# A change to a kernel

A Trainium2 kernel in raw Bass for eight cores. Each change is traced through the code before it is run; then its result is given, and at the end why.

## The inputs

From the reference program:

~~~python
kernel_name = 'mk_seq_preln_d1_jaxref_1024_6810e4'
def setup_inputs(seed: int = 0):
    np.random.seed(seed)
    _w = jnp.asarray
    def _L0_attn_setup():
        import jax, jax.numpy as jnp
        import numpy as np
        D_MODEL = 1024
        N_HEAD = 16
        HEAD_DIM = D_MODEL // N_HEAD
        LN_EPS = 1e-05
        def _split_heads(y, B, T):
            return y.reshape(B, T, N_HEAD, HEAD_DIM).transpose(1, 0, 2, 3)
        def _layernorm(y, gamma, beta):
            mu = jnp.mean(y, axis=-1, keepdims=True)
            var = jnp.mean(jnp.square(y - mu), axis=-1, keepdims=True)
            return (y - mu) * jax.lax.rsqrt(var + LN_EPS) * gamma + beta
        key = jax.random.key(seed)
        ks = jax.random.split(key, 8)
        B, T = (2, 2048)
        s = 1.0 / np.sqrt(D_MODEL)
        x = jax.random.normal(ks[0], (B, T, D_MODEL), dtype=jnp.float32)
        Wq = jax.random.uniform(ks[1], (D_MODEL, D_MODEL), jnp.float32, -s, s)
        Wk = jax.random.uniform(ks[2], (D_MODEL, D_MODEL), jnp.float32, -s, s)
        Wv = jax.random.uniform(ks[3], (D_MODEL, D_MODEL), jnp.float32, -s, s)
        Wg = jax.random.uniform(ks[4], (D_MODEL, D_MODEL), jnp.float32, -s, s)
        Wo = jax.random.uniform(ks[5], (D_MODEL, D_MODEL), jnp.float32, -s, s)
        gamma = jnp.ones((D_MODEL,), jnp.float32)
        beta = jnp.zeros((D_MODEL,), jnp.float32)
        return {'x': x, 'Wq': Wq, 'Wk': Wk, 'Wv': Wv, 'Wg': Wg, 'Wo': Wo, 'gamma': gamma, 'beta': beta}
    _L0_attn_in = _L0_attn_setup()
    def _L0_ffn_setup():
        import jax, jax.numpy as jnp
        import numpy as np
        DIM = 1024
        HIDDEN = 3072
        SCALE = 1.0 / 127.0
        def _dequant(w_int, dtype):
            return w_int.astype(dtype) * jnp.asarray(SCALE, dtype)
        key = jax.random.key(seed)
        k_x, k_g, k_u, k_d = jax.random.split(key, 4)
        x = jax.random.normal(k_x, (4, 2048, DIM), dtype=jnp.float32)
        w_gate = jax.random.randint(k_g, (HIDDEN, DIM), -127, 128, dtype=jnp.int32)
        w_up = jax.random.randint(k_u, (HIDDEN, DIM), -127, 128, dtype=jnp.int32)
        w_down = jax.random.randint(k_d, (DIM, HIDDEN), -127, 128, dtype=jnp.int32)
        return {'x': x, 'w_gate': w_gate, 'w_up': w_up, 'w_down': w_down}
    _L0_ffn_in = _L0_ffn_setup()
    _d = {
        "L0_attn_x": _L0_attn_in["x"],
        "L0_attn_Wq": _L0_attn_in["Wq"],
        "L0_attn_Wk": _L0_attn_in["Wk"],
        "L0_attn_Wv": _L0_attn_in["Wv"],
        "L0_attn_Wg": _L0_attn_in["Wg"],
        "L0_attn_Wo": _L0_attn_in["Wo"],
        "L0_attn_gamma": _L0_attn_in["gamma"],
        "L0_attn_beta": _L0_attn_in["beta"],
        "L0_ffn_w_gate": _L0_ffn_in["w_gate"],
        "L0_ffn_w_up": _L0_ffn_in["w_up"],
        "L0_ffn_w_down": _L0_ffn_in["w_down"],
    }
    _x0 = _d["L0_attn_x"]
    _d["L0_attn_x"] = jax.random.normal(jax.random.fold_in(jax.random.key(seed), 1), (1, 16384, 1024), dtype=_x0.dtype)
    del _x0
    return _d
~~~

## The kernel

This version passes the check below. Parts that the changes do not touch are left out, as marked.

~~~python
import numpy as np
import concourse.bass as bass
import concourse.mybir as mybir
from concourse.bass_utils import run_bass_kernel_spmd
F32 = mybir.dt.float32
BF16 = mybir.dt.bfloat16
I32 = mybir.dt.int32
AF = mybir.ActivationFunctionType
ALU = mybir.AluOpType
NCORES = 8
D = 1024
C = 64
TILE = 128
T_OWN = 2048
WU = 256
T_ALL = T_OWN + WU
HID = 3072
NHC = HID // TILE
SCL = 1.0 / 127.0
EPS = 1e-5
NW = 18
NT = [2, 4, 4, 4, 4]
TB = [0, 2, 6, 10, 14]
NG = 5
V_RING = 7
NS = 6
NKT = 4
F_EARLY = 4
def group_of(w):
    return 0 if w < 2 else 1 + (w - 2) // 4
def place(w):
    return w if w < 2 else (w - 2) % 4
# ... lines 33 to 47 left out
def hidden_order():
    early = [(hc, t4) for t4 in range(3) for hc in range(F_EARLY)]
    late = [(hc, 3) for hc in range(F_EARLY)]
    rest = [(hc, t4) for hc in range(F_EARLY, NHC) for t4 in range(4)]
    return early, late, rest
def order():
    out = []
    tiles = ("G", "V", "K", "Q", "F", "KT")
    def take(queue, n):
        got = []
        while queue and n:
            got.append(queue.pop(0))
            n -= got[-1][0] in tiles
        while queue and queue[0][0] not in tiles and not n:
            got.append(queue.pop(0))
        return got
# ... lines 64 to 67 left out
    for hf in range(2):
# ... lines 69 to 96 left out
    early, late, last = hidden_order()
    for g in range(1, NG):
        if g + 1 < NG:
# ... lines 100 to 102 left out
                for n in range(8):
                    queue.insert(i + 1 + 2 * n, ("x2t", n))
                i = queue.index(("V", NW - 3, 0))
                for n in (8, 9):
                    queue.insert(i + 2 * (n - 8), ("x2t", n))
                queue[i:i] = [("wgu", hc) for hc in range(F_EARLY)]
            counts = [(2, 1, 2, 1, 2)] * 4
        else:
            queue = [("F", hc, t4, k) for hc, t4 in early for k in "gu"]
            counts = [(2, 1, 0, 1, 1), (2, 1, 0, 1, 1), (1, 1, 0, 1, 1), (1, 1, 0, 1, 1)]
        for i in range(4):
            w = TB[g] + i
            n = counts[i]
            out.append(("A", w))
            out += take(queue, n[0])
            out.append(("B", w))
# ... lines 119 to 146 left out
    def __init__(self, sem):
        self.n = {}
        self.last = (sem, 0)
    def saw(self, sem):
        self.n[sem.name] = self.n.get(sem.name, 0) + 1
        self.last = (sem, self.n[sem.name])
def build_program():
    nc = bass.Bass("TRN2", target_bir_lowering=False)
    xs = nc.dram_tensor("xs", [T_ALL, D], F32, kind="ExternalInput")
    wqT = nc.dram_tensor("wqT", [D, D], F32, kind="ExternalInput")
    wkT = nc.dram_tensor("wkT", [D, D], F32, kind="ExternalInput")
    wvT = nc.dram_tensor("wvT", [D, D], F32, kind="ExternalInput")
    wgT = nc.dram_tensor("wgT", [D, D], F32, kind="ExternalInput")
    woT = nc.dram_tensor("woT", [D, D], F32, kind="ExternalInput")
    gamT = nc.dram_tensor("gamT", [TILE, 8], F32, kind="ExternalInput")
    betT = nc.dram_tensor("betT", [TILE, 8], F32, kind="ExternalInput")
    wgi = nc.dram_tensor("wgi", [D, HID], I32, kind="ExternalInput")
    wui = nc.dram_tensor("wui", [D, HID], I32, kind="ExternalInput")
    wdi = nc.dram_tensor("wdi", [HID, D], I32, kind="ExternalInput")
    out = nc.dram_tensor("out", [T_OWN, D], F32, kind="ExternalOutput")
    x2d = nc.dram_tensor("x2d", [T_OWN, D], F32)
    a2d = nc.dram_tensor("a2d", [10 * TILE, D], BF16)
    tri = np.triu(np.ones((C, C), np.float32))
    maskt = nc.inline_tensor(np.tile(tri, (2, 8)), "mask_rep")
# ... lines 171 to 173 left out
    KB = 1024
    BASE = 16512
    def at(name, cols, dtype, kb):
        return nc.alloc_sbuf_tensor_at(name, [TILE, cols], dtype, offset=int(BASE + kb * KB))
# ... lines 178 to 183 left out
    s_q = [at(f"s_q{i}", 4096, BF16, 96 + 8 * i) for i in range(2)]
# ... lines 185 to 187 left out
    s_km = [at(f"s_km{i}", D, BF16, 146 + 2 * i) for i in range(2)]
    s_x = [at(f"s_x{i}", D, F32, 150 + 4 * i) for i in range(2)]
    s_xn = [at(f"s_xn{i}", D, BF16, 158 + 2 * i) for i in range(2)]
    s_e = [at(f"s_e{i}", 512, F32, 162 + 2 * i) for i in range(2)]
    s_S = [at(f"s_S{i}", 512, BF16, 166 + i) for i in range(4)]
    s_P = [at(f"s_P{i}", D, BF16, 170 + 2 * i) for i in range(2)]
    s_y = [at(f"s_y{i}", D, BF16, 174 + 2 * i) for i in range(2)]
    s_sq = at("s_sq", D, BF16, 178)
    s_h = [at(f"s_h{i}", 512, BF16, 180 + i) for i in range(3)]
    s_ht = at("s_ht", 512, F32, 183)
    s_xr = [at(f"s_xr{i}", D, F32, 185 + 4 * i) for i in range(2)]
    s_a2 = [at(f"s_a2{i}", D, BF16, 193 + 2 * i) for i in range(2)]
    s_mask = at("s_mask", 512, BF16, 197)
    s_bw = at("s_bw", D, BF16, 198)
# ... lines 202 to 204 left out
    c_one = s_c[:, 2 * TILE:2 * TILE + 1]
    s_eps = at("s_eps", 1, F32, 202)
    s_gam = at("s_gam", 8, F32, 201)
    s_bet = at("s_bet", 8, F32, 201.0625)
    s_st = [at(f"s_st{i}", 32, F32, 201.125 + 0.125 * i) for i in range(6)]
# ... lines 210 to 212 left out
    s_x2T = at("s_x2T", 16 * D, BF16, 0)
    s_wgu = [at(f"s_wgu{i}", 2048, BF16, 32 + 4 * i) for i in range(4)]
    s_hff = [at(f"s_hff{i}", 2048, BF16, 48 + 4 * i) for i in range(NHC)]
    s_wd = at("s_wd", NHC * D, BF16, 144)
    s_x2 = [at(f"s_x2{i}", D, F32, 192 + 4 * i) for i in range(2)]
    s_act = [at(f"s_act{i}", 512, F32, 203 + 2 * i) for i in range(2)]
    p_ring = [nc.alloc_psum_tensor(f"p_r{i}", [TILE, 512], F32) for i in range(3)]
    p_b = [nc.alloc_psum_tensor(f"p_b{i}", [TILE, 512], F32) for i in range(2)]
    p_s = [nc.alloc_psum_tensor(f"p_s{i}", [TILE, 512], F32) for i in range(2)]
    p_m = nc.alloc_psum_tensor("p_m", [TILE, 512], F32)
    S = nc.alloc_semaphore
    w_in = {n: S(f"w_{n}") for n in ("wg0", "wg1", "wk", "wv", "wq", "wo", "sq", "c")}
    x_in = [S(f"x_in{i}") for i in range(NS)]
    xt_in = [S(f"xt_in{i}") for i in range(8)]
    kt_in = [S(f"kt_in{i}") for i in range(2)]
    xr_in = [S(f"xr_in{i}") for i in range(2)]
    x2_out = [S(f"x2_out{i}") for i in range(2)]
    a2_out = [S(f"a2_out{i}") for i in range(2)]
    x2t_in = [S(f"x2t_in{i}") for i in range(8)]
    wgu_in = [S(f"wgu_in{i}") for i in range(4)]
    wd_in = S("wd_in")
    rs_in = [S(f"rs_in{i}") for i in range(2)]
    o_out = [S(f"o_out{i}") for i in range(2)]
    pe_g, pe_l, pe_v, pe_k, pe_q = S("pe_g"), S("pe_l"), S("pe_v"), S("pe_k"), S("pe_q")
    pe_wo, pe_qk, pe_st, pe_y = S("pe_wo"), S("pe_qk"), S("pe_st"), S("pe_y")
    pe_t, pe_kt = S("pe_t"), S("pe_kt")
    pe_ys, pe_o, pe_f, pe_d = S("pe_ys"), S("pe_o"), S("pe_f"), S("pe_d")
    a_e, a_S, a_E, a_v, a_sq, a_si = S("a_e"), S("a_S"), S("a_E"), S("a_v"), S("a_sq"), S("a_si")
    a_r1 = S("a_r1")
    a_xn, a_a2, a_m, a_ry = S("a_xn"), S("a_a2"), S("a_m"), S("a_ry")
    v_m, v_s1, v_k, v_q, v_ec = S("v_m"), S("v_s1"), S("v_k"), S("v_q"), S("v_ec")
    v_bw, v_wo, v_mask, v_add, v_h, v_y = S("v_bw"), S("v_wo"), S("v_mask"), S("v_add"), S("v_h"), S("v_y")
    v_xn, v_t, v_km = S("v_xn"), S("v_t"), S("v_km")
    v_ys, v_o, v_s2, v_hff, v_res = S("v_ys"), S("v_o"), S("v_s2"), S("v_hff"), S("v_res")
    g_vs, g_xb, g_gb = S("g_vs"), S("g_xb"), S("g_gb")
    steps = order()
    RING = {"T": 1, "KT": 1, "G": 1, "L": 1, "V": 1, "K": 1, "Q": 1, "F": 1, "D": 1, "C": 2, "wo": 4}
    p_ring = p_ring + p_b + p_s
    bank = {}
    n_ring = 0
    n_banks = 7
    for st in steps:
        if st == ("A", 0):
            n_ring, n_banks = 0, 3
        for i in range(RING.get(st[0], 0)):
            if st[0] == "wo" and i >= 2:
                bank[(*st, i)] = 1 + i
            else:
                bank[(*st, i)] = n_ring % n_banks
                n_ring += 1
    f_at = {}
    for st in steps:
        if st[0] == "F" and st[3] == "g":
            f_at[st[1:3]] = len(f_at)
    n_of = {}
    for st in steps:
# ... lines 269 to 272 left out
    def decays(g):
        return 1 + max(n_of[(TB[g] + i, hf)] for i in range(NT[g]) for hf in range(2))
    def real(w):
        return w - 2
    def turned(w):
        g, wl = group_of(w), place(w)
        return xt_in[4 * (g % 2) + wl], 16 * (g // 2)
    def rows_of(w):
        if w < NS:
            return s_xs[w], x_in[w], 16
        return s_x[w % 2], x_in[w % 2], 16 * ((w - NS) // 2 + 2)
    def attention_over(e):
        e.wait_ge(pe_o, 32)
        e.wait_ge(a_a2, 16)
        e.wait_ge(x2_out[0], 16 * 8)
        e.wait_ge(x2_out[1], 16 * 8)
        for i in range(4, 8):
            e.wait_ge(x2t_in[i], 16 * 2)
    def tensor_program(t):
        busy = [None] * 7
        def ring(key):
            b = bank[key]
            if busy[b] is not None:
                t.wait_ge(*busy[b])
            return b
        for st in steps:
            kind = st[0]
            if kind == "T":
# ... lines 301 to 305 left out
                for q in range(4):
                    mm = t.matmul(p_ring[b][:, TILE * q:TILE * (q + 1)],
                                  s_xn[w % 2][:, 512 * hf + TILE * q:512 * hf + TILE * (q + 1)],
                                  c_id, start=True, stop=True)
                mm.then_inc(pe_t, 1)
                busy[b] = (v_t, 2 * w + hf + 1)
            elif kind == "KT":
# ... lines 313 to 316 left out
                for q in range(4):
                    at_k = 1024 * wl + 512 * hf + TILE * q
                    mm = t.matmul(p_ring[b][:, TILE * q:TILE * (q + 1)], s_k[g % 2][:, at_k:at_k + TILE],
                                  c_id, start=True, stop=True)
                mm.then_inc(pe_kt, 1)
                busy[b] = (v_km, 2 * w + hf + 1)
            elif kind == "G":
# ... lines 324 to 358 left out
            elif kind in ("K", "Q"):
# ... lines 360 to 369 left out
                if kind == "K":
                    mm.then_inc(pe_k, 1)
                    busy[b] = (v_k, 8 * g + p + 1)
                else:
                    mm.then_inc(pe_q, 1)
                    busy[b] = (v_q, 8 * (g - 1) + p + 1)
            elif kind == "wo":
                t.wait_ge(w_in["wo"], 16)
                t.wait_ge(g_gb, 2)
                for i in range(4):
# ... lines 380 to 382 left out
                    for j in range(8):
                        mm = t.matmul(p_ring[b][:], lhs[:, TILE * j:TILE * (j + 1)],
                                      s_wo[:, D * j + 512 * hf:D * j + 512 * (hf + 1)],
                                      start=(j == 0), stop=(j == 7))
                    mm.then_inc(pe_wo, 1)
                    busy[b] = (v_bw, i + 1) if i < 2 else (v_wo, 14 + i - 1)
            elif kind == "A":
                w = st[1]
                g, wl, r = group_of(w), place(w), w - 2
                if w >= 2:
                    t.wait_ge(v_k, 8 * (g + 1))
                    t.wait_ge(v_q, 8 * g)
                    for par in range(2):
                        if r:
                            t.wait_ge(a_sq, 2 * (r - 1) + par + 1)
                            t.wait_ge(v_y, 2 * (r - 1) + par + 1)
                        else:
                            t.wait_ge(*busy[3 + par])
                        for h in range(16):
                            hp, p = h % 2, h // 2
                            rows = slice(64 * hp, 64 * (hp + 1))
                            at_c = 512 * p + TILE * wl + C * par
                            at_k = 1024 * wl + TILE * p + C * par
                            mm = t.matmul(p_b[par][rows, C * p:C * (p + 1)],
                                          s_k[g % 2][rows, at_k:at_k + C],
                                          s_q[g % 2][rows, at_c:at_c + C], start=True, stop=True)
                        mm.then_inc(pe_qk, 1)
                if w < NKT:
                    t.wait_ge(v_km, 2 * (w + 1))
                else:
                    t.wait_ge(kt_in[w % 2], 16 * (w // 2 - NKT // 2 + 1))
                t.wait_ge(a_v, 2 * (w + 1))
                for par in range(2):
                    if w:
                        t.wait_ge(v_add, 2 * (w - 1) + par + 1)
                    elif busy[5 + par] is not None:
                        t.wait_ge(*busy[5 + par])
                    rows = slice(C * par, C * (par + 1))
                    for h in range(16):
                        hp, p = h % 2, h // 2
                        mm = t.matmul(p_s[par][64 * hp:64 * (hp + 1), C * p:C * (p + 1)],
                                      s_km[w % 2][rows, 64 * h:64 * (h + 1)],
                                      s_V[w % V_RING][rows, 64 * h:64 * (h + 1)], start=True, stop=True)
                    mm.then_inc(pe_st, 1)
            elif kind == "B":
                w = st[1]
                g, wl, r = group_of(w), place(w), w - 2
                t.wait_ge(g_vs, 2 * (r + 1))
                for par in range(2):
                    t.wait_ge(v_mask, 2 * r + par + 1)
                    t.wait_ge(v_h, 2 * w + par)
                    s_hc = s_h[(2 * w + par) % 3]
                    for h in range(16):
                        hp, p = h % 2, h // 2
                        rows = slice(64 * hp, 64 * (hp + 1))
                        out_ap = p_b[par][rows, C * p:C * (p + 1)]
                        s_v = s_V[w % V_RING] if hp == par else s_VS[w % 2]
                        t.matmul(out_ap, s_v[rows, 64 * h:64 * (h + 1)],
                                 s_P[w % 2][rows, 512 * par + C * p:512 * par + C * (p + 1)],
                                 start=True, stop=False)
                        at_c = 512 * p + TILE * wl + C * par
                        mm = t.matmul(out_ap, s_hc[rows, 64 * p:64 * (p + 1)],
                                      s_q[g % 2][rows, at_c:at_c + C], start=False, stop=True)
                    mm.then_inc(pe_y, 1)
            elif kind == "C":
                w = st[1]
                r = w - 2
                t.wait_ge(v_y, 2 * (r + 1))
                if r >= 8:
                    t.wait_ge(v_ys, r - 7)
                c0 = 2 * (r % 8)
                for j in range(8):
                    t.matmul(p_m[:, c0:c0 + 1], s_y[w % 2][:, TILE * j:TILE * (j + 1)], c_one,
                             start=(j == 0), stop=(j == 7))
                t.wait_ge(a_sq, 2 * (r + 1))
                for j in range(8):
                    mm = t.matmul(p_m[:, c0 + 1:c0 + 2], s_sq[:, TILE * j:TILE * (j + 1)], c_one,
                                  start=(j == 0), stop=(j == 7))
                mm.then_inc(pe_ys, 1)
                if r == 0:
                    t.wait_ge(v_wo, 16)
                for hf in range(2):
                    b = ring((*st, hf))
                    for j in range(8):
                        mm = t.matmul(p_ring[b][:], s_y[w % 2][:, TILE * j:TILE * (j + 1)],
                                      s_wo[:, D * j + 512 * hf:D * j + 512 * (hf + 1)],
                                      start=(j == 0), stop=(j == 7))
                    mm.then_inc(pe_o, 1)
                    busy[b] = (v_o, 2 * r + hf + 1)
            elif kind == "F":
                hc, t4, what = st[1:]
# ... lines 474 to 481 left out
                for j in range(8):
                    mm = t.matmul(p_ring[b][:], s_wgu[hc % 4][:, at_w + TILE * j:at_w + TILE * (j + 1)],
                                  s_x2T[:, 4096 * t4 + 512 * j:4096 * t4 + 512 * (j + 1)],
                                  start=(j == 0), stop=(j == 7))
                mm.then_inc(pe_f, 1)
                busy[b] = (a_si, i + 1) if what == "g" else (v_hff, i + 1)
            elif kind == "D":
# ... lines 489 to 493 left out
                for hc in range(NHC):
                    mm = t.matmul(p_ring[b][:], s_hff[hc][:, TILE * ts:TILE * (ts + 1)],
                                  s_wd[:, D * hc + 512 * hf:D * hc + 512 * (hf + 1)],
                                  start=(hc == 0), stop=(hc == NHC - 1))
                mm.then_inc(pe_d, 1)
                busy[b] = (v_res, 2 * ts + hf + 1)
    def vector_program(v):
        own = Own(v_m)
        def moments(src, st, sem):
            for hf in range(2):
                v.bn_stats(st[:, 6 * hf:6 * hf + 6], src[:, 512 * hf:512 * (hf + 1)]).then_inc(v_m, 1)
                own.saw(v_m)
            v.wait_ge(*own.last)
            v.bn_aggr(st[:, 12:14], st[:, 0:12]).then_inc(v_m, 1)
            own.saw(v_m)
            v.wait_ge(*own.last)
            v.tensor_scalar(st[:, 15:16], st[:, 12:13], -1.0, None, ALU.mult).then_inc(sem, 1)
            own.saw(sem)
# ... lines 512 to 515 left out
        for st in steps:
# ... lines 517 to 584 left out
            elif kind == "wm":
                j = st[1]
                for hf in range(2):
                    v.wait_ge(pe_wo, 3 + hf)
                    part = s_wo[:, D * j + 512 * hf:D * j + 512 * (hf + 1)]
                    v.scalar_tensor_tensor(part, part, s_gam[:, j:j + 1], p_ring[bank[("wo", 2 + hf)]][:],
                                           ALU.mult, ALU.subtract).then_inc(v_wo, 1)
                    own.saw(v_wo)
            elif kind == "A":
                w = st[1]
                g, wl, r = group_of(w), place(w), w - 2
                if w >= 2:
                    for par in range(2):
                        v.wait_ge(pe_qk, 2 * r + par + 1)
                        v.tensor_tensor(s_P[w % 2][:, 512 * par:512 * (par + 1)], p_b[par][:],
                                        s_mask[:], ALU.mult).then_inc(v_mask, 1)
                        own.saw(v_mask)
                for par in range(2):
                    ci = 2 * w + par
                    v.wait_ge(pe_st, ci + 1)
                    v.wait_ge(*((v_h, ci) if ci else own.last))
                    v.tensor_tensor(s_ht[:], p_s[par][:], s_h[ci % 3][:], ALU.add).then_inc(v_add, 1)
                    own.saw(v_add)
                    v.wait_ge(*own.last)
                    e0 = 8 * (2 * wl + par)
                    v.tensor_tensor(
                        s_h[(ci + 1) % 3][:].rearrange("p (q o) -> p q o", o=C),
                        s_ht[:].rearrange("p (q o) -> p q o", o=C),
                        s_ec[g % 2][:, e0:e0 + 8].unsqueeze(2).broadcast_to([TILE, 8, C]),
                        ALU.mult).then_inc(v_h, 1)
                    own.saw(v_h)
            elif kind == "B":
                w = st[1]
                r = w - 2
                if r >= 2:
                    v.wait_ge(pe_o, 2 * (r - 1))
                for par in range(2):
                    v.wait_ge(pe_y, 2 * r + par + 1)
                    v.tensor_copy(
                        s_y[w % 2][:].rearrange("p (q c o) -> p q c o", q=8, o=C)[:, :, par, :],
                        p_b[par][:].rearrange("p (q o) -> p q o", o=C)).then_inc(v_y, 1)
                    own.saw(v_y)
            elif kind == "C":
                w = st[1]
                r = w - 2
                sm = s_st[2 + w % 2]
                c0 = 2 * (r % 8)
                v.wait_ge(pe_ys, r + 1)
                if r >= 2:
                    v.wait_ge(v_o, 2 * (r - 1))
                v.tensor_scalar(sm[:, 0:2], p_m[:, c0:c0 + 2], 1.0 / D, None, ALU.mult).then_inc(v_m, 1)
                own.saw(v_m)
                v.wait_ge(*own.last)
                v.scalar_tensor_tensor(sm[:, 2:3], sm[:, 0:1], sm[:, 0:1], sm[:, 1:2],
                                       ALU.mult, ALU.subtract).then_inc(v_ys, 1)
                own.saw(v_ys)
                v.wait_ge(a_ry, r + 1)
                v.wait_ge(g_xb, r + 1)
                for hf in range(2):
                    v.wait_ge(pe_o, 2 * r + hf + 1)
                    half = s_xr[w % 2][:, 512 * hf:512 * (hf + 1)]
                    v.scalar_tensor_tensor(half, p_ring[bank[(*st, hf)]][:], sm[:, 4:5], half,
                                           ALU.mult, ALU.add).then_inc(v_o, 1)
                    own.saw(v_o)
            elif kind == "ln2":
                w = st[1]
                r = w - 2
                v.wait_ge(v_o, 2 * (r + 1))
                if r >= 2:
                    v.wait_ge(a_a2, r - 1)
                moments(s_xr[w % 2], s_st[4 + w % 2], v_s2)
            elif kind == "F" and st[3] == "u":
                hc, t4 = st[1:3]
                i = f_at[(hc, t4)]
                v.wait_ge(pe_f, 2 * (i + 1))
                v.wait_ge(a_si, i + 1)
                if hc == F_EARLY and t4 == 0:
                    attention_over(v)
                v.scalar_tensor_tensor(s_hff[hc][:, 512 * t4:512 * (t4 + 1)], p_ring[bank[(*st, 0)]][:],
                                       SCL * SCL, s_act[i % 2][:], ALU.mult, ALU.mult).then_inc(v_hff, 1)
                own.saw(v_hff)
            elif kind == "D":
                ts, hf = st[1:]
                v.wait_ge(pe_d, 2 * ts + hf + 1)
                v.wait_ge(rs_in[ts % 2], 16 * (ts // 2 + 1))
                half = s_x2[ts % 2][:, 512 * hf:512 * (hf + 1)]
                v.tensor_tensor(half, p_ring[bank[(*st, 0)]][:], half, ALU.add).then_inc(v_res, 1)
                own.saw(v_res)
    def scalar_program(s):
        own = Own(a_m)
        def roots(sm, sem):
            s.activation(sm[:, 16:17], sm[:, 13:14], AF.Ln, bias=s_eps[:]).then_inc(a_m, 1)
            own.saw(a_m)
            s.wait_ge(*own.last)
            s.activation(sm[:, 14:15], sm[:, 16:17], AF.Exp, scale=-0.5).then_inc(sem, 1)
            own.saw(sem)
        def normed(dst, src, sm, free, sem):
            roots(sm, a_m)
            s.wait_ge(*own.last)
            s.activation(sm[:, 17:18], sm[:, 15:16], AF.Copy, scale=sm[:, 14:15]).then_inc(a_m, 1)
            own.saw(a_m)
            s.wait_ge(*own.last)
            if free is not None:
                s.wait_ge(*free)
            s.activation(dst[:], src[:], AF.Identity, scale=sm[:, 14:15], bias=sm[:, 17:18]).then_inc(sem, 1)
            own.saw(sem)
        s.wait_ge(v_m, 2)
        s.activation(s_st[5][:, 16:17], s_eps[:], AF.Ln).then_inc(a_m, 1)
        own.saw(a_m)
        for st in steps:
            kind = st[0]
            if kind == "G":
                n = n_of[st[1:]]
                s.wait_ge(pe_g, n + 1)
                if n >= 2:
                    s.wait_ge(a_S, n - 1)
                s.activation(s_e[n % 2][:], p_ring[bank[(*st, 0)]][:], AF.Exp, scale=-1.0).then_inc(a_e, 1)
                s.wait_ge(a_e, n + 1)
                if n >= 4:
                    s.wait_ge(pe_l, n - 3)
                s.activation(s_S[n % 4][:], s_e[n % 2][:], AF.Ln, bias=1.0).then_inc(a_S, 1)
            elif kind == "ln1" and st[1] < NS:
                w = st[1]
                s.wait_ge(v_s1, w + 1)
                roots(s_st[w % 2], a_r1)
            elif kind == "n1" and st[1] >= NS:
                w = st[1]
                s.wait_ge(v_s1, w + 1)
                free = (pe_t, 2 * (w - 1)) if w < NS + 2 else turned(w - 2)
                normed(s_xn[w % 2], s_x[w % 2], s_st[w % 2], free, a_xn)
            elif kind == "C":
                r = st[1] - 2
                sm = s_st[2 + r % 2]
                s.wait_ge(v_ys, r + 1)
                s.activation(sm[:, 3:4], sm[:, 2:3], AF.Ln, scale=-1.0, bias=s_eps[:]).then_inc(a_m, 1)
                own.saw(a_m)
                s.wait_ge(*own.last)
                s.activation(sm[:, 4:5], sm[:, 3:4], AF.Exp, scale=-0.5).then_inc(a_ry, 1)
                own.saw(a_ry)
            elif kind == "n2":
                w = st[1]
                r = w - 2
                s.wait_ge(v_s2, r + 1)
                if r < 2:
                    free = None
# ... lines 730 to 734 left out
            elif kind == "L":
                w, hf = st[1:]
                g, wl = group_of(w), place(w)
                s.wait_ge(pe_l, n_of[(w, hf)] + 1)
                if g >= 2 and wl == 0 and hf == 0:
                    if g > 2:
                        s.wait_ge(pe_y, 2 * real(TB[g - 1]))
                    else:
                        s.wait_ge(pe_st, 4)
                cum = p_ring[bank[(*st, 0)]][:]
                s.activation(
                    s_q[g % 2][:].rearrange("p (q t) -> p q t", q=8)[:, 4 * hf:4 * hf + 4, TILE * wl:TILE * (wl + 1)],
                    cum.rearrange("p (q t) -> p q t", q=4), AF.Exp, scale=-1.0).then_inc(a_E, 1)
                at_w = 1024 * wl + 512 * hf
                s.activation(s_k[g % 2][:, at_w:at_w + 512], cum, AF.Exp, scale=1.0).then_inc(a_E, 1)
            elif kind == "V":
                w, hf = st[1:]
                s.wait_ge(pe_v, 2 * w + hf + 1)
                if w >= V_RING and hf == 0:
                    s.wait_ge(pe_st, 2 * (w - V_RING + 1))
                    if w - V_RING >= 2:
                        s.wait_ge(pe_y, 2 * (real(w - V_RING) + 1))
                        s.wait_ge(g_vs, 2 * (real(w - V_RING) + 1))
                s.activation(s_V[w % V_RING][:, 512 * hf:512 * (hf + 1)], p_ring[bank[(*st, 0)]][:],
                             AF.Copy).then_inc(a_v, 1)
            elif kind == "B":
                w = st[1]
                r = w - 2
                if r:
                    s.wait_ge(pe_ys, r)
                for par in range(2):
                    s.wait_ge(v_y, 2 * r + par + 1)
                    s.activation(
                        s_sq[:].rearrange("p (q c o) -> p q c o", q=8, o=C)[:, :, par, :],
                        p_b[par][:].rearrange("p (q o) -> p q o", o=C), AF.Square).then_inc(a_sq, 1)
            elif kind == "F" and st[3] == "g":
                hc, t4 = st[1:3]
                i = f_at[(hc, t4)]
                s.wait_ge(pe_f, 2 * i + 1)
                if i >= 2:
                    s.wait_ge(v_hff, i - 1)
                s.activation(s_act[i % 2][:], p_ring[bank[(*st, 0)]][:], AF.Silu, scale=SCL).then_inc(a_si, 1)
    def sync_program(sy):
        def load_x(w):
            x, sem, n = rows_of(w)
            if w >= NS:
                sy.wait_ge(*((v_xn, w - NS + 1) if w < NS + 2 else (a_xn, w - NS - 1)))
            sy.dma_start(out=x[:], in_=xs.ap()[TILE * w:TILE * (w + 1), :]).then_inc(sem, 16)
        def turn_k(w):
            g, wl = group_of(w), place(w)
            sy.wait_ge(v_k, 8 * (g + 1))
            if w >= 2:
                sy.wait_ge(pe_st, 2 * (w - 1))
            sy.dma_start(
                out=s_km[w % 2][:].rearrange("p (q c) -> p q c", c=TILE),
                in_=s_k[g % 2][:, 1024 * wl:1024 * (wl + 1)],
                transpose=True).then_inc(kt_in[w % 2], 16)
        load_x(0)
        load_x(1)
        for st in steps:
# ... lines 795 to 797 left out
            elif kind == "n1" and st[1] >= NS:
# ... lines 799 to 801 left out
                if g >= 2:
                    sy.wait_ge(pe_v, 2 * TB[g - 1])
                    sy.wait_ge(pe_k, 8 * (g - 1))
                sy.dma_start(
                    out=s_xT[g % 2][:].rearrange("p (j q c) -> p j q c", j=8, q=4)[:, :, wl, :],
                    in_=s_xn[w % 2][:].rearrange("p (j c) -> p j c", j=8),
                    transpose=True).then_inc(turned(w)[0], 16)
                if w + 2 < NW:
                    load_x(w + 2)
            elif kind == "B":
                if st[1] + 2 < NW:
                    turn_k(st[1] + 2)
            elif kind == "xr":
                w = st[1]
                r = w - 2
                if r < 2:
                    sy.wait_ge(v_xn, w + 1)
# ... lines 819 to 822 left out
            elif kind == "ln2":
                w = st[1]
                r = w - 2
                sy.wait_ge(v_o, 2 * (r + 1))
                sy.dma_start(out=x2d.ap()[TILE * r:TILE * (r + 1), :], in_=s_xr[w % 2][:]).then_inc(x2_out[w % 2], 16)
            elif kind == "n2":
# ... lines 829 to 833 left out
                else:
                    sy.wait_ge(pe_k, 8 * NG)
                    sy.dma_start(
                        out=s_x2T[:].rearrange("p (s j q c) -> p s j q c", s=4, j=8, q=4)[:, r // 4, :, r % 4, :],
                        in_=s_a2[w % 2][:].rearrange("p (j c) -> p j c", j=8),
                        transpose=True).then_inc(x2t_in[2 * (r // 4) + r % 2], 16)
            elif kind == "x2t":
                r = st[1]
# ... lines 842 to 868 left out
    def gpsimd_program(g_):
        def load_w(s_w, w, sem):
            g_.dma_start(out=s_w[:].rearrange("p (i e) -> p i e", i=8),
                         in_=w.ap().rearrange("(i p) e -> p i e", p=TILE)).then_inc(sem, 16)
        g_.dma_start(out=s_c[:], in_=sqt.ap()).then_inc(w_in["sq"], 16)
        for hf in range(2):
            g_.dma_start(
# ... lines 876 to 878 left out
            if hf == 0:
                for w in range(2, NS):
                    g_.dma_start(out=s_xs[w][:], in_=xs.ap()[TILE * w:TILE * (w + 1), :]).then_inc(x_in[w], 16)
        g_.dma_start(out=s_mask[:], in_=maskt.ap()).then_inc(w_in["c"], 16)
        g_.dma_start(out=s_gam[:], in_=gamT.ap()).then_inc(w_in["c"], 16)
        g_.dma_start(out=s_bet[:], in_=betT.ap()).then_inc(w_in["c"], 16)
        load_w(s_wk, wkT, w_in["wk"])
        load_w(s_wv, wvT, w_in["wv"])
        load_w(s_wq, wqT, w_in["wq"])
        load_w(s_wo, woT, w_in["wo"])
        own = Own(g_vs)
        def swap_v(w):
            r = w - 2
            g_.wait_ge(a_v, 2 * (w + 1))
            if r >= 2:
                g_.wait_ge(pe_y, 2 * (r - 1))
            for par in range(2):
                if own.last[1]:
                    g_.wait_ge(*own.last)
                g_.tensor_copy(s_VS[w % 2][64 * par:64 * (par + 1), :],
                               s_V[w % V_RING][64 * (1 - par):64 * (2 - par), :]).then_inc(g_vs, 1)
                own.saw(g_vs)
        g_.wait_ge(w_in["c"], 16 * 3)
        g_.wait_ge(w_in["sq"], 16)
        g_.wait_ge(v_xn, NS - 1)
        for buf, col, sc in ((s_gb, s_gam, 1.0 / D), (s_bb, s_bet, 1.0)):
            for j in range(8):
# ... lines 906 to 909 left out
        for st in steps:
# ... lines 911 to 915 left out
            elif kind == "xr":
                w = st[1]
                r = w - 2
                g_.wait_ge(xr_in[w % 2], 16 * (r // 2 + 1))
                if r == 0:
                    g_.wait_ge(v_bw, 2)
                if own.last[1]:
                    g_.wait_ge(*own.last)
                g_.tensor_tensor(s_xr[w % 2][:], s_xr[w % 2][:], s_bw[:], ALU.add).then_inc(g_xb, 1)
                own.saw(g_xb)
            elif kind == "wgu":
                hc = st[1]
                if hc == 0:
                    g_.wait_ge(pe_q, 8 * (NG - 1))
                elif hc >= F_EARLY:
                    last = max(f_at[(hc - 4, t4)] for t4 in range(4))
# ... lines 932 to 947 left out
        def _(t):
            tensor_program(t)
        @block.vector
        def _(v):
            vector_program(v)
        @block.scalar
        def _(s):
            scalar_program(s)
        @block.sync
        def _(sy):
            sync_program(sy)
        @block.gpsimd
        def _(g_):
            gpsimd_program(g_)
# ... lines 962 to 986 left out
def kernel(**inputs):
    in_maps = _shard_inputs(inputs)
    nc = build_program()
    res = run_bass_kernel_spmd(nc, in_maps, core_ids=list(range(NCORES)))
    outs = [np.asarray(res.results[c]["out"]) for c in range(NCORES)]
    full = np.concatenate(outs, axis=0).reshape(1, 16384, D)
    return full.astype(np.float32)
~~~

## The check

Each version is built for the chip and then run in the instruction-level simulator with its race detector on. The run must end, and the outputs must be finite and agree with the reference within bounds. A version can fail by a data race, a semaphore race, a deadlock, NaN or inf, wrong values, a read of memory that it has not written, or a refusal by the build. The simulator fills memory that was never written with NaN and refuses most reads of bytes that still belong to an earlier tile.

## Change 1, to the kernel above

~~~diff
--- before.py
+++ after.py
@@ -106,10 +106,10 @@
                 for n in (8, 9):
                     queue.insert(i + 2 * (n - 8), ("x2t", n))
                 queue[i:i] = [("wgu", hc) for hc in range(F_EARLY)]
-            counts = [(2, 1, 2, 1, 2)] * 4
+            counts = [(2, 2, 2, 1, 1)] * 4
         else:
             queue = [("F", hc, t4, k) for hc, t4 in early for k in "gu"]
-            counts = [(2, 1, 0, 1, 1), (2, 1, 0, 1, 1), (1, 1, 0, 1, 1), (1, 1, 0, 1, 1)]
+            counts = [(2, 4, 0, 0, 0)] * 4
         for i in range(4):
             w = TB[g] + i
             n = counts[i]
@@ -191,8 +191,8 @@
     s_e = [at(f"s_e{i}", 512, F32, 162 + 2 * i) for i in range(2)]
     s_S = [at(f"s_S{i}", 512, BF16, 166 + i) for i in range(4)]
     s_P = [at(f"s_P{i}", D, BF16, 170 + 2 * i) for i in range(2)]
-    s_y = [at(f"s_y{i}", D, BF16, 174 + 2 * i) for i in range(2)]
-    s_sq = at("s_sq", D, BF16, 178)
+    s_y = at("s_y", D, BF16, 174)
+    s_yT = at("s_yT", D, BF16, 176)
     s_h = [at(f"s_h{i}", 512, BF16, 180 + i) for i in range(3)]
     s_ht = at("s_ht", 512, F32, 183)
     s_xr = [at(f"s_xr{i}", D, F32, 185 + 4 * i) for i in range(2)]
@@ -216,14 +216,14 @@
     s_wd = at("s_wd", NHC * D, BF16, 144)
     s_x2 = [at(f"s_x2{i}", D, F32, 192 + 4 * i) for i in range(2)]
     s_act = [at(f"s_act{i}", 512, F32, 203 + 2 * i) for i in range(2)]
-    p_ring = [nc.alloc_psum_tensor(f"p_r{i}", [TILE, 512], F32) for i in range(3)]
+    p_ring = [nc.alloc_psum_tensor(f"p_r{i}", [TILE, 512], F32) for i in range(4)]
     p_b = [nc.alloc_psum_tensor(f"p_b{i}", [TILE, 512], F32) for i in range(2)]
     p_s = [nc.alloc_psum_tensor(f"p_s{i}", [TILE, 512], F32) for i in range(2)]
-    p_m = nc.alloc_psum_tensor("p_m", [TILE, 512], F32)
     S = nc.alloc_semaphore
     w_in = {n: S(f"w_{n}") for n in ("wg0", "wg1", "wk", "wv", "wq", "wo", "sq", "c")}
     x_in = [S(f"x_in{i}") for i in range(NS)]
     xt_in = [S(f"xt_in{i}") for i in range(8)]
+    yt_in = S("yt_in")
     kt_in = [S(f"kt_in{i}") for i in range(2)]
     xr_in = [S(f"xr_in{i}") for i in range(2)]
     x2_out = [S(f"x2_out{i}") for i in range(2)]
@@ -236,13 +236,14 @@
     pe_g, pe_l, pe_v, pe_k, pe_q = S("pe_g"), S("pe_l"), S("pe_v"), S("pe_k"), S("pe_q")
     pe_wo, pe_qk, pe_st, pe_y = S("pe_wo"), S("pe_qk"), S("pe_st"), S("pe_y")
     pe_t, pe_kt = S("pe_t"), S("pe_kt")
-    pe_ys, pe_o, pe_f, pe_d = S("pe_ys"), S("pe_o"), S("pe_f"), S("pe_d")
-    a_e, a_S, a_E, a_v, a_sq, a_si = S("a_e"), S("a_S"), S("a_E"), S("a_v"), S("a_sq"), S("a_si")
+    pe_o, pe_f, pe_d = S("pe_o"), S("pe_f"), S("pe_d")
+    a_e, a_S, a_E, a_v, a_y, a_si = S("a_e"), S("a_S"), S("a_E"), S("a_v"), S("a_y"), S("a_si")
     a_r1 = S("a_r1")
     a_xn, a_a2, a_m, a_ry = S("a_xn"), S("a_a2"), S("a_m"), S("a_ry")
     v_m, v_s1, v_k, v_q, v_ec = S("v_m"), S("v_s1"), S("v_k"), S("v_q"), S("v_ec")
-    v_bw, v_wo, v_mask, v_add, v_h, v_y = S("v_bw"), S("v_wo"), S("v_mask"), S("v_add"), S("v_h"), S("v_y")
+    v_bw, v_wo, v_mask, v_add, v_h = S("v_bw"), S("v_wo"), S("v_mask"), S("v_add"), S("v_h")
     v_xn, v_t, v_km = S("v_xn"), S("v_t"), S("v_km")
+    v_yv = S("v_yv")
     v_ys, v_o, v_s2, v_hff, v_res = S("v_ys"), S("v_o"), S("v_s2"), S("v_hff"), S("v_res")
     g_vs, g_xb, g_gb = S("g_vs"), S("g_xb"), S("g_gb")
     steps = order()
@@ -250,13 +251,13 @@
     p_ring = p_ring + p_b + p_s
     bank = {}
     n_ring = 0
-    n_banks = 7
+    n_banks = 8
     for st in steps:
         if st == ("A", 0):
-            n_ring, n_banks = 0, 3
+            n_ring, n_banks = 0, 4
         for i in range(RING.get(st[0], 0)):
             if st[0] == "wo" and i >= 2:
-                bank[(*st, i)] = 1 + i
+                bank[(*st, i)] = 2 + i
             else:
                 bank[(*st, i)] = n_ring % n_banks
                 n_ring += 1
@@ -289,7 +290,7 @@
         for i in range(4, 8):
             e.wait_ge(x2t_in[i], 16 * 2)
     def tensor_program(t):
-        busy = [None] * 7
+        busy = [None] * 8
         def ring(key):
             b = bank[key]
             if busy[b] is not None:
@@ -394,10 +395,10 @@
                     t.wait_ge(v_q, 8 * g)
                     for par in range(2):
                         if r:
-                            t.wait_ge(a_sq, 2 * (r - 1) + par + 1)
-                            t.wait_ge(v_y, 2 * (r - 1) + par + 1)
+                            t.wait_ge(a_y, 2 * (r - 1) + par + 1)
+                            t.wait_ge(v_ys, 2 * (r - 1) + par + 1)
                         else:
-                            t.wait_ge(*busy[3 + par])
+                            t.wait_ge(*busy[4 + par])
                         for h in range(16):
                             hp, p = h % 2, h // 2
                             rows = slice(64 * hp, 64 * (hp + 1))
@@ -415,8 +416,8 @@
                 for par in range(2):
                     if w:
                         t.wait_ge(v_add, 2 * (w - 1) + par + 1)
-                    elif busy[5 + par] is not None:
-                        t.wait_ge(*busy[5 + par])
+                    elif busy[6 + par] is not None:
+                        t.wait_ge(*busy[6 + par])
                     rows = slice(C * par, C * (par + 1))
                     for h in range(16):
                         hp, p = h % 2, h // 2
@@ -428,43 +429,31 @@
                 w = st[1]
                 g, wl, r = group_of(w), place(w), w - 2
                 t.wait_ge(g_vs, 2 * (r + 1))
-                for par in range(2):
-                    t.wait_ge(v_mask, 2 * r + par + 1)
-                    t.wait_ge(v_h, 2 * w + par)
-                    s_hc = s_h[(2 * w + par) % 3]
-                    for h in range(16):
-                        hp, p = h % 2, h // 2
+                t.wait_ge(v_mask, 2 * (r + 1))
+                t.wait_ge(v_h, 2 * w + 1)
+                for p in range(8):
+                    for hp, par in ((0, 0), (1, 1), (0, 1), (1, 0)):
+                        h = 2 * p + hp
                         rows = slice(64 * hp, 64 * (hp + 1))
-                        out_ap = p_b[par][rows, C * p:C * (p + 1)]
+                        out_ap = p_b[hp][64 * par:64 * (par + 1), C * p:C * (p + 1)]
                         s_v = s_V[w % V_RING] if hp == par else s_VS[w % 2]
-                        t.matmul(out_ap, s_v[rows, 64 * h:64 * (h + 1)],
-                                 s_P[w % 2][rows, 512 * par + C * p:512 * par + C * (p + 1)],
-                                 start=True, stop=False)
+                        t.matmul(out_ap, s_P[w % 2][rows, 512 * par + C * p:512 * par + C * (p + 1)],
+                                 s_v[rows, 64 * h:64 * (h + 1)], start=True, stop=False)
                         at_c = 512 * p + TILE * wl + C * par
-                        mm = t.matmul(out_ap, s_hc[rows, 64 * p:64 * (p + 1)],
-                                      s_q[g % 2][rows, at_c:at_c + C], start=False, stop=True)
-                    mm.then_inc(pe_y, 1)
+                        mm = t.matmul(out_ap, s_q[g % 2][rows, at_c:at_c + C],
+                                      s_h[(2 * w + par) % 3][rows, 64 * p:64 * (p + 1)],
+                                      start=False, stop=True)
+                mm.then_inc(pe_y, 1)
             elif kind == "C":
                 w = st[1]
                 r = w - 2
-                t.wait_ge(v_y, 2 * (r + 1))
-                if r >= 8:
-                    t.wait_ge(v_ys, r - 7)
-                c0 = 2 * (r % 8)
-                for j in range(8):
-                    t.matmul(p_m[:, c0:c0 + 1], s_y[w % 2][:, TILE * j:TILE * (j + 1)], c_one,
-                             start=(j == 0), stop=(j == 7))
-                t.wait_ge(a_sq, 2 * (r + 1))
-                for j in range(8):
-                    mm = t.matmul(p_m[:, c0 + 1:c0 + 2], s_sq[:, TILE * j:TILE * (j + 1)], c_one,
-                                  start=(j == 0), stop=(j == 7))
-                mm.then_inc(pe_ys, 1)
+                t.wait_ge(yt_in, 16 * (r + 1))
                 if r == 0:
                     t.wait_ge(v_wo, 16)
                 for hf in range(2):
                     b = ring((*st, hf))
                     for j in range(8):
-                        mm = t.matmul(p_ring[b][:], s_y[w % 2][:, TILE * j:TILE * (j + 1)],
+                        mm = t.matmul(p_ring[b][:], s_yT[:, TILE * j:TILE * (j + 1)],
                                       s_wo[:, D * j + 512 * hf:D * j + 512 * (hf + 1)],
                                       start=(j == 0), stop=(j == 7))
                     mm.then_inc(pe_o, 1)
@@ -616,34 +605,26 @@
             elif kind == "B":
                 w = st[1]
                 r = w - 2
+                sm = s_st[2 + w % 2]
                 if r >= 2:
-                    v.wait_ge(pe_o, 2 * (r - 1))
-                for par in range(2):
-                    v.wait_ge(pe_y, 2 * r + par + 1)
-                    v.tensor_copy(
-                        s_y[w % 2][:].rearrange("p (q c o) -> p q c o", q=8, o=C)[:, :, par, :],
-                        p_b[par][:].rearrange("p (q o) -> p q o", o=C)).then_inc(v_y, 1)
-                    own.saw(v_y)
+                    v.wait_ge(v_o, 2 * (r - 1))
+                for hf in range(2):
+                    v.wait_ge(a_y, 2 * r + hf + 1)
+                    v.bn_stats(sm[:, 6 * hf:6 * hf + 6], p_b[hf][:]).then_inc(v_ys, 1)
+                    own.saw(v_ys)
+                v.wait_ge(*own.last)
+                v.bn_aggr(sm[:, 12:14], sm[:, 0:12]).then_inc(v_yv, 1)
+                own.saw(v_yv)
             elif kind == "C":
                 w = st[1]
                 r = w - 2
                 sm = s_st[2 + w % 2]
-                c0 = 2 * (r % 8)
-                v.wait_ge(pe_ys, r + 1)
-                if r >= 2:
-                    v.wait_ge(v_o, 2 * (r - 1))
-                v.tensor_scalar(sm[:, 0:2], p_m[:, c0:c0 + 2], 1.0 / D, None, ALU.mult).then_inc(v_m, 1)
-                own.saw(v_m)
-                v.wait_ge(*own.last)
-                v.scalar_tensor_tensor(sm[:, 2:3], sm[:, 0:1], sm[:, 0:1], sm[:, 1:2],
-                                       ALU.mult, ALU.subtract).then_inc(v_ys, 1)
-                own.saw(v_ys)
                 v.wait_ge(a_ry, r + 1)
                 v.wait_ge(g_xb, r + 1)
                 for hf in range(2):
                     v.wait_ge(pe_o, 2 * r + hf + 1)
                     half = s_xr[w % 2][:, 512 * hf:512 * (hf + 1)]
-                    v.scalar_tensor_tensor(half, p_ring[bank[(*st, hf)]][:], sm[:, 4:5], half,
+                    v.scalar_tensor_tensor(half, p_ring[bank[(*st, hf)]][:], sm[:, 14:15], half,
                                            ALU.mult, ALU.add).then_inc(v_o, 1)
                     own.saw(v_o)
             elif kind == "ln2":
@@ -712,15 +693,6 @@
                 s.wait_ge(v_s1, w + 1)
                 free = (pe_t, 2 * (w - 1)) if w < NS + 2 else turned(w - 2)
                 normed(s_xn[w % 2], s_x[w % 2], s_st[w % 2], free, a_xn)
-            elif kind == "C":
-                r = st[1] - 2
-                sm = s_st[2 + r % 2]
-                s.wait_ge(v_ys, r + 1)
-                s.activation(sm[:, 3:4], sm[:, 2:3], AF.Ln, scale=-1.0, bias=s_eps[:]).then_inc(a_m, 1)
-                own.saw(a_m)
-                s.wait_ge(*own.last)
-                s.activation(sm[:, 4:5], sm[:, 3:4], AF.Exp, scale=-0.5).then_inc(a_ry, 1)
-                own.saw(a_ry)
             elif kind == "n2":
                 w = st[1]
                 r = w - 2
@@ -761,12 +733,13 @@
                 w = st[1]
                 r = w - 2
                 if r:
-                    s.wait_ge(pe_ys, r)
-                for par in range(2):
-                    s.wait_ge(v_y, 2 * r + par + 1)
-                    s.activation(
-                        s_sq[:].rearrange("p (q c o) -> p q c o", q=8, o=C)[:, :, par, :],
-                        p_b[par][:].rearrange("p (q o) -> p q o", o=C), AF.Square).then_inc(a_sq, 1)
+                    s.wait_ge(yt_in, 16 * r)
+                s.wait_ge(pe_y, r + 1)
+                for hp in range(2):
+                    s.activation(s_y[:].rearrange("p (q e o) -> p q e o", q=8, o=C)[:, :, hp, :],
+                                 p_b[hp][:].rearrange("p (q o) -> p q o", o=C), AF.Copy).then_inc(a_y, 1)
+                s.wait_ge(v_yv, r + 1)
+                roots(s_st[2 + w % 2], a_ry)
             elif kind == "F" and st[3] == "g":
                 hc, t4 = st[1:3]
                 i = f_at[(hc, t4)]
@@ -809,6 +782,12 @@
                 if w + 2 < NW:
                     load_x(w + 2)
             elif kind == "B":
+                r = st[1] - 2
+                sy.wait_ge(a_y, 2 * (r + 1))
+                if r:
+                    sy.wait_ge(pe_o, 2 * r)
+                sy.dma_start(out=s_yT[:].rearrange("p (q c) -> p q c", c=TILE), in_=s_y[:],
+                             transpose=True).then_inc(yt_in, 16)
                 if st[1] + 2 < NW:
                     turn_k(st[1] + 2)
             elif kind == "xr":
~~~

### Trace

**Step 1. The hunks in order.**
- `counts` for the projection queue and for the last group: where filler tiles sit between A, B and later steps.
- `s_y` becomes one buffer at 174 KB. `s_yT` takes 176 KB. `s_sq` (178 KB) goes.
- `p_ring` grows from 3 to 4 banks and `p_m` goes.
- `yt_in` and `v_yv` are added. `pe_ys`, `a_sq`, `v_y` go, and `a_y` arrives.
- `n_banks` goes 7 to 8 and 3 to 4. The late `wo` banks become `2 + i`, `busy` has 8 entries, and the `busy` indices become `4 + par` and `6 + par`.
- TensorE A: waits on `a_y` and `v_ys`.
- TensorE B: operands swapped, output `p_b[hp][64 * par:...]`, and one `pe_y` increment.
- TensorE C: sums removed, `s_yT` as lhsT.
- Vector B/C: `bn_stats`/`bn_aggr` from `p_b`, scale at `sm[:, 14:15]`.
- Scalar: C branch removed. B copies to `s_y` and calls `roots`.
- Sync B: a transposing DMA `s_y` to `s_yT`, before `turn_k`.

**Step 2. Banks.** The total is 4 + 2 + 2 = 8 tensors of 512 fp32, one 2 KiB bank each, so all eight are used. `p_b` is now at indices 4 and 5, and `p_s` at 6 and 7. The late `wo` entries i = 2, 3 give 4 and 5, which are the `p_b` banks, and `t.wait_ge(*busy[4 + par])` at r = 0 matches. The renumbering is consistent.

**Step 3. Does the new B product compute the right thing?** A leaves `s_P` as [keys at 64·hp, queries]. With it as lhsT and `s_v` [keys, dims] as rhs, the output is [queries, dims] at partitions 64·par, columns 64·p, bank hp. The second product uses `s_q` [dk, queries] against `s_h` [dk, dv], which has the same shape. Head h = 2p + hp agrees with the scalar copy, which puts bank hp at `[:, :, hp, :]`.

**Step 4. Do two row tiles share a bank × quadrant?** Rows are `64 * hp` and the bank is `p_b[hp]`, so each row tile has its own bank. The Trainium skill warns that a `first_mm` clears bits over a bank × quadrants. Here each start matmul is followed at once by its accumulating partner, before the next start. No open group is cleared.

**Step 5. State inputs of B.** `t.wait_ge(v_h, 2 * w + 1)` covers both chunks, since `s_h[(2w) % 3]` and `s_h[(2w+1) % 3]` come from updates 2w and 2w + 1. At w = 2 that is `v_h` ≥ 5. Vector A(2) supplies that value without needing B(2).

**Step 6. Reads of `p_b` by Scalar and Vector.** Vector waits `a_y` ≥ 2r + hf + 1, so its read of bank hf follows the scalar copy of that bank. It can overlap only the scalar copy of the other bank. The next QK waits both `a_y` and `v_ys` per bank. No collision follows.

**Step 7. `s_y` and `s_yT` reuse.** Scalar B waits `yt_in` ≥ 16r before rewriting `s_y`. The DMA waits `a_y` 2(r+1) and, for r > 0, `pe_o` 2r before rewriting `s_yT`. TensorE C waits `yt_in` 16(r+1) and `pe_o` follows it, so only one DMA on `yt_in` is in flight. Ordered by those lines.

**Step 8. Small statistics.** `roots` reads column 13, written by `bn_aggr` under `v_yv`, and writes 16 and 14. Vector C reads 14 after `a_ry`. Reuse of `sm` two tiles later waits `v_o` 2(r-1). These close.

**Step 9. What still counts `pe_y` by two?** The old code had `mm.then_inc(pe_y, 1)` inside `for par in range(2)`, giving 2 per tile. The new line is at the level after the `for p` loop, so it runs once per tile: after B for real tile r the value is r + 1. Scalar B was adapted (`s.wait_ge(pe_y, r + 1)`). The printed lines that no hunk touches are:
- gpsimd `swap_v`: `if r >= 2: g_.wait_ge(pe_y, 2 * (r - 1))`
- Scalar V: `s.wait_ge(pe_y, 2 * (real(w - V_RING) + 1))`
- Scalar L: `s.wait_ge(pe_y, 2 * real(TB[g - 1]))`

**Step 10. `swap_v` by hand.** It gates the writes of `s_VS` and increments `g_vs` twice per tile. TensorE B waits `g_vs` ≥ 2(r + 1) before its matmuls.
- r = 0 and 1 (w = 2, 3): no `pe_y` wait, and `g_vs` reaches 4.
- r = 2 (w = 4): waits `pe_y` ≥ 2, which is B(2) and B(3) done. Reachable; formerly it meant B(2) alone. `g_vs` reaches 6.
- r = 3 (w = 5): waits `pe_y` ≥ 4. Tiles r = 0, 1, 2 give 3, so the fourth increment must come from B(5).
- B(5) on TensorE first needs `t.wait_ge(g_vs, 8)`. Those last two increments come from `swap_v(5)`, which sits behind its own wait.

Could another increment break the cycle? Every printed increment of `pe_y` is the one in B, and the printed `g_vs` increments are those in `swap_v`. The call site of `swap_v` lies in left-out lines, but wherever it is called for w = 5 the wait value is 4. GpSimd and TensorE wait on each other for ever.

**Step 11. The scalar waits.** For V at w = 13, `real(6)` = 4, so the wait is `pe_y` ≥ 10, meaning B(11) in place of B(6). For L with g = 3 the wait is `pe_y` ≥ 8, meaning B(9) in place of B(5). Both are over-long as well. V at w = 9 wants 2, that is B(3), and its place in the queue is in left-out `order` lines. If it sits before scalar B(3), whose `a_y` feeds the next QK, the stall only comes earlier, and it is the same kind.

**Step 12. Could a race come first?** The stale waits are stronger than before, so they permit no new overlap. The removed `pe_ys` and `v_y` waits are replaced by `yt_in`, `a_y` and `v_ys` in steps 6 and 7. Left-out lines of `sync_program` and `scalar_program` cannot be checked for the removed names, and nothing is rested on them.

**Step 13. Weighing.** The cycle in step 10 holds on every schedule, at tile w = 5 at the latest. The new arithmetic and buffer reuse look sound up to there. The forecast is that the run stops with GpSimd waiting for `pe_y` ≥ 4 and TensorE waiting for `g_vs` ≥ 8.

Verdict before the run: it deadlocks (chance of passing: 2 in 100).

### Result

The version deadlocked.

~~~text
DeadlockException: Deadlock detected!
simulate(): machine quiescent with 5 timeline(s) still parked — deadlock:
  Core 0: PE waits for PL, PL waits for PE.
  Core 0: PE is stuck at I-1719 (EventSemaphore, just before kernel.py:440): g_vs (Sem192) is 6 and must be >= 8. PL I-9983 (TensorCopy, kernel.py:877) would add 1, but comes 2 instructions after I-9981, where PL is stuck; 25 more instructions would add to it.
  Core 0: PL is stuck at I-9981 (EventSemaphore, just before kernel.py:877): pe_y (Sem156) is 3 and must be >= 4. PE I-1785 (Matmult, kernel.py:443) would add 1, but comes 66 instructions after I-1719, where PE is stuck; 12 more instructions would add to it.
  Core 0: ACT is stuck at I-8761 (EventSemaphore, just before kernel.py:739): pe_y (Sem156) is 3 and must be >= 4. PE I-1785 (Matmult, kernel.py:443) would add 1, but comes 66 instructions after I-1719, where PE is stuck; 12 more instructions would add to it.
  Core 0: SP is stuck at I-9623 (EventSemaphore, just before kernel.py:789): a_y (Sem166) is 6 and must be >= 8. ACT I-8762 (Activation, kernel.py:739) would add 1, but comes 1 instruction after I-8761, where ACT is stuck; 25 more instructions would add to it.
  Core 0: DVE is stuck at I-7474 (EventSemaphore, just before kernel.py:613): a_y (Sem166) is 6 and must be >= 7. ACT I-8762 (Activation, kernel.py:739) would add 1, but comes 1 instruction after I-8761, where ACT is stuck; 25 more instructions would add to it.
~~~

## Trying a fix

Step 10 found this fault: PL holds `pe_y` at 3 against 4, PE holds `g_vs` at 6 against 8. ACT's 4 is the adapted `r + 1`; SP and DVE starve on `a_y`. The three factors of two listed in step 9 must go.

~~~diff
--- before.py
+++ after.py
@@ -711,5 +711,5 @@
                 if g >= 2 and wl == 0 and hf == 0:
                     if g > 2:
-                        s.wait_ge(pe_y, 2 * real(TB[g - 1]))
+                        s.wait_ge(pe_y, real(TB[g - 1]))
                     else:
                         s.wait_ge(pe_st, 4)
@@ -726,5 +726,5 @@
                     s.wait_ge(pe_st, 2 * (w - V_RING + 1))
                     if w - V_RING >= 2:
-                        s.wait_ge(pe_y, 2 * (real(w - V_RING) + 1))
+                        s.wait_ge(pe_y, real(w - V_RING) + 1)
                         s.wait_ge(g_vs, 2 * (real(w - V_RING) + 1))
                 s.activation(s_V[w % V_RING][:, 512 * hf:512 * (hf + 1)], p_ring[bank[(*st, 0)]][:],
@@ -871,5 +871,5 @@
             g_.wait_ge(a_v, 2 * (w + 1))
             if r >= 2:
-                g_.wait_ge(pe_y, 2 * (r - 1))
+                g_.wait_ge(pe_y, r - 1)
             for par in range(2):
                 if own.last[1]:
~~~

`swap_v` for r = 3 now needs `pe_y` 2, already reached, and still covers B of r = 1, the last reader of that `s_VS` buffer. The V and L waits again name B of w - 7 and the last tile of group g - 2. Buffer reuse keeps its old order. The risk is a stale `pe_y` count in left-out lines, or a later fault in the changed filler order or the new `s_yT` path; neither shows in the printed waits. Chance of passing: 84 in 100.

The patched version passed the check.

The run confirms that the build and the simulated run of the patched version end without a deadlock or race and within bounds; a chip was not tried. The patch cures the fault and gives up nothing of the change: each rescaled wait again names the tile it named before. The hunks for V and L were not run alone, but the printed numbers show that both are needed. For w = 17 the unpatched V wait asks for `pe_y` ≥ 18, and the 16 real tiles give only 16. For g = 4 the unpatched L wait asks for 16, which includes B of tiles 14 to 17, and those read the `s_q` that this L has still to write. No printed wait on `pe_y` keeps the old unit; the forecast leaves left-out lines open.

## Why change 1 failed

The rule comes from the code: a wait's number must follow the increments per trip of the semaphore it waits on. Before the change two increments of `pe_y` per tile made the doubled targets in `swap_v`, V and L exact. A chip would hang too (not run), since both engines wait on real semaphores.

The trace in hindsight. The forecast was right, by the right cause. Steps 9 and 10 decided it, and both hold. One conditional in step 11 claims too much, though its values hold on a recount. Its conditional about V at w = 9 does not follow: scalar B(3) itself waits for `pe_y` ≥ 2, the same count, and the `a_y` of scalar B(3) feeds the QK of A(4), which comes after B(3) on TensorE, so a place just before scalar B(3) adds no stall. A place before scalar B(2), whose `a_y` the QK of A(3) needs, would close a cycle. The place itself is in left-out `order` lines; `pe_y` reached 3, so no lasting stall came at B(3). The soundness found in steps 2 to 8 for banks, operands and reuse agrees with the patched version, which leaves those lines alone and passes; that settles nothing about the chip.

To carry over. When a change alters how often a semaphore is incremented per tile, list every wait on that semaphore on all engines, including lines no hunk touches, and recompute each target in the new unit, following the first trip where a target names the waiter's own dependent.
